# A change to a kernel

A Trainium2 kernel in raw Bass. Each change is traced through the code before it is run; then its result is given, and at the end why.

## The inputs

The reference program's inputs, by name, type and shape:

~~~text
x: float32 [8, 512, 512]
ctx_1024: float32 [8, 512, 512]
mask_1x1xSxS2_ik0: int32 [1, 1, 512, 512]
L0_xattn_wq: float32 [512, 512]
L0_xattn_wk: float32 [512, 64]
L0_xattn_wv: float32 [512, 64]
L0_xattn_wo: float32 [512, 512]
L0_ffn_Wr: float32 [512, 8]
L0_ffn_Wg: float32 [8, 512, 256]
L0_ffn_Wu: float32 [8, 512, 256]
L0_ffn_Wd: float32 [8, 256, 512]
L0_ffn_Sg: float32 [512, 512]
L0_ffn_Su: float32 [512, 512]
L0_ffn_Sd: float32 [512, 512]
L0_ffn_expert_bias: float32 [8]
~~~

## The kernel

This version passes the check below. Parts that the changes do not touch are left out, as marked.

~~~python
import itertools
import math
from contextlib import ExitStack
import numpy as np
import concourse.bass as bass
from concourse import mybir
F32, F32R, I32, U32 = mybir.dt.float32, mybir.dt.float32r, mybir.dt.int32, mybir.dt.uint32
ALU = mybir.AluOpType
ACT = mybir.ActivationFunctionType
P = 128
B, L, D = 8, 512, 512
TOKENS = B * L
TILES = TOKENS // P
TT = L // P
DC = D // P
# ... lines 16 to 21 left out
E, F, FS = 8, 256, 512
FC = F // P
CW = 2 * F + D // FC
VISITS = (TOKENS * 2 + E * (P - 1)) // P
BLOCK = TT * P
BLOCKS = TOKENS // BLOCK
W_SLOTS, X_SLOTS, Y_SLOTS, XN_SLOTS = 4, 8, 3, 4
PAIRS_AHEAD, GATHERS = 4, 4
COLUMNS = 6
SLOTS = E * TOKENS + (VISITS + 1) * P
# ... lines 32 to 37 left out
def tables(nc):
# ... lines 39 to 47 left out
    selector = np.zeros((DC, 32, E), np.float32)
    selector[:, 0:E] = np.eye(E)
    def constant(name, array):
        return nc.inline_tensor(array.astype(np.float32), name=name).ap()
    return dict(
# ... lines 53 to 56 left out
        columns=constant("c_columns", np.concatenate([np.arange(P)[:, None], np.tile(np.arange(E), (P, 1))], 1)),
        selector=constant("c_selector", selector.reshape(P, E)),
# ... lines 59 to 61 left out
def attention_phase(nc, k, x_rows, ctx_rows, mask, wq, wk, wv, wo, x2_rows):
    with ExitStack() as ctx:
# ... lines 64 to 69 left out
        half = sb("half", [P, 1])
# ... lines 71 to 73 left out
        wq_hi, wq_lo = sb("wq_hi", [P, DC, D], F32R), sb("wq_lo", [P, DC, D], F32R)
        wo_hi, wo_lo = sb("wo_hi", [P, DC, D], F32R), sb("wo_lo", [P, DC, D], F32R)
        wkv = sb("wkv", [P, DC, 2 * KV])
        x_in, ctx_in, x_res = sb("x_in", [P, 2, D]), sb("ctx_in", [P, 2, D]), sb("x_res", [P, 2, D])
# ... lines 78 to 101 left out
        names = "const_in kv_in wq_in wo_in mask_in wq_rounded wo_rounded weights_split consts_ready half_ready bias_ready ctx_used "
# ... lines 103 to 108 left out
        s = {n: ctx.enter_context(nc.semaphore("a_" + n)) for n in names.split()}
        x_loaded, ctx_loaded, res_loaded, stored = (
            [ctx.enter_context(nc.semaphore(f"a_{n}{i}")) for i in range(2)] for n in ("x_in", "ctx_in", "x_res", "stored"))
        STATS, XN, XT, Q, KT, WO = ({slot: t for t, slot in enumerate(slots)} for slots in (
# ... lines 113 to 123 left out
        def weigh_steps(part, h):
            g = h // GH - 1
            if g == -1:
                return [(g, c) for c in range(TT)] if h == 0 and part != "first" else [None] * TT
            return {0: [None, (g, 0), None, (g, 1)], 1: [None, (g, 2), None, (g, 3)]}.get(h % GH, [None] * TT)
        def scale_slot(part, h):
            if h == 1 and part != "first":
                return -1
            return h // GH - 1 if h % GH == 2 and h > GH else None
        def turns(first, last):
            order = []
            for h in range(H):
                if h % GH == 0 and not (first and h == 0):
# ... lines 137 to 139 left out
                if h % GH == 1 and not (first and h == 1):
                    order.append(("spread", h // GH - 1))
                if h in WO and not first:
# ... lines 143 to 157 left out
        orders = {"start": start, "first": turns(True, False), "middle": turns(False, False), "last": turns(False, True),
                  "end": [("inverse", -1), ("spread", -1)] + [("wo", t) for t in range(TT)]}
        before = {"first": "start", "middle": "middle", "last": "middle", "end": "last"}
        assert len(orders["middle"]) % 2 == 0 and orders["first"][-2:] == orders["middle"][-2:]
        bank_of_first = {"middle": 0, "last": 0, "first": len(orders["first"]) % 2, "end": len(orders["last"]) % 2}
        bank_of_first["start"] = (bank_of_first["first"] + len(start)) % 2
        def bank(part, kind, i):
            return psum[:, 6 + (bank_of_first[part] + orders[part].index((kind, i))) % 2, :]
        KINDS = {"xT": (TT, 1, "xT_split"), "ctxT": (TT, 1, "ctxT_ready"), "q": (TT, 1, "q_rotated"), "kv": (TT, 1, "kv_read"),
                 "kT": (TT, 1, "kT_ready"), "qT": (H, 0, "qT_ready"), "inverse": (HG, 0, "inverseT_ready"),
                 "spread": (HG, 0, "spread_ready"), "wo": (TT, -1, "x2_ready")}
        def upto(b, kind, i):
            per, ahead, _ = KINDS[kind]
            return b * per + (ahead * per + i + 1)
# ... lines 172 to 174 left out
        def bodies(eng, body):
            body("start", -1, 1)
            body("first", 0, 0)
# ... lines 178 to 182 left out
        with nc.Block() as block:
            @block.sync
            def _(sp):
                for i in range(2):
                    sp.sem_inc(stored[i], 16)
                def load_tile(b, t):
                    wait_count(sp, s["xn_ready"], b * TT + (TT + t - 1))
                    sp.dma_start(x_in[:, t % 2], x_rows[b * TT + (TT + t)]).then_inc(x_loaded[t % 2], 16)
# ... lines 191 to 194 left out
                def store(b, t):
                    sp.wait_ge(s["x2_ready"], b * TT + (t - TT + 1))
                    sp.dma_start(x2_rows[b * TT + (t - TT)], x2[:, t % 2]).then_inc(stored[t % 2], 16)
                def body(part, b, par):
                    if part == "start":
                        for dst, src in ((ident, k["ident"]), (pick_raw, k["pick"]), (rope_q, k["rope_q"]), (rope_k, k["rope_k"])):
                            sp.dma_start(dst[:], src).then_inc(s["const_in"], 16)
# ... lines 202 to 229 left out
            def _(pool):
                def inverse_root(b, t):
                    pool.wait_ge(s["moments_ready"], upto(b, "xT", t))
                    nc.gpsimd.tensor_tensor(rstd[:], moments[:, 1:2], half[:], ALU.pow).then_inc(s["rstd_ready"], 1)
# ... lines 234 to 264 left out
                def body(part, b, par):
                    if part == "start":
                        nc.gpsimd.memset(half[:], -0.5).then_inc(s["half_ready"], 1)
                        pool.wait_ge(s["half_ready"], 1)
# ... lines 269 to 373 left out
            def _(pe):
                pe.wait_ge(s["consts_ready"], 2)
# ... lines 376 to 473 left out
                def body(part, b, par):
# ... lines 475 to 503 left out
                    for h in range(H):
# ... lines 505 to 524 left out
                        if h % GH == 1 and not (part == "first" and h == 1):
# ... lines 526 to 542 left out
            def _(dve):
                def moments_of(b, t):
                    n = upto(b, "xT", t)
                    dve.wait_ge(x_loaded[t % 2], b * 32 + (48 + 16 * (t // 2)))
                    nc.vector.bn_stats(stats[:], x_in[:, t % 2]).then_inc(s["stats_ready"], 1)
                    dve.wait_ge(s["stats_ready"], n)
                    alone(dve, s["passed"])
                    wait_count(dve, s["xn_ready"], n - 1)
                    alone(dve, s["passed"])
                    nc.vector.bn_aggr(moments[:], stats[:]).then_inc(s["aggregated"], 1)
                    dve.wait_ge(s["aggregated"], n)
                    nc.vector.tensor_scalar(moments[:, 1:2], moments[:, 1:2], EPS, None, ALU.add).then_inc(s["moments_ready"], 1)
                def normalise(b, t):
                    n = upto(b, "xT", t)
                    dve.wait_ge(s["rstd_ready"], n)
                    wait_count(dve, s["xT_rounded"], n - 1)
                    nc.vector.tensor_scalar(xn[:], x_in[:, t % 2], moments[:, 0:1], rstd[:, 0:1], ALU.subtract, ALU.mult).then_inc(s["xn_ready"], 1)
                def x_low(part, b, t):
                    dve.wait_ge(s["xT_rounded"], upto(b, "xT", t))
                    nc.vector.tensor_tensor(xT_lo[:, t % 2], bank(part, "xT", t), xT_hi[:, t % 2].bitcast(F32), ALU.subtract).then_inc(s["xT_split"], 1)
                def rotate(src, table, t, heads, cos_part, sin_part):
                    halves = src.rearrange("p (h r d) -> p h r d", h=heads, r=2)
                    cos = table[:, t, 0].unsqueeze(1).broadcast_to([P, heads, DK])
                    sin = table[:, t, 1].rearrange("p (r d) -> p r d", r=2)
                    nc.vector.tensor_tensor(cos_part[:].rearrange("p (h d) -> p h d", h=heads), src.rearrange("p (h d) -> p h d", h=heads), cos, ALU.mult)
                    out = sin_part[:].rearrange("p (h r d) -> p h r d", h=heads, r=2)
                    nc.vector.tensor_tensor(out[:, :, 0], halves[:, :, 1], sin[:, 0].unsqueeze(1).broadcast_to([P, heads, DK // 2]), ALU.mult)
                    return nc.vector.tensor_tensor(out[:, :, 1], halves[:, :, 0], sin[:, 1].unsqueeze(1).broadcast_to([P, heads, DK // 2]), ALU.mult)
# ... lines 571 to 616 left out
                def body(part, b, par):
                    if part == "start":
                        dve.wait_ge(s["const_in"], 64)
                        nc.vector.tensor_copy(ident_r[:], ident[:]).then_inc(s["consts_ready"], 1)
                        nc.vector.tensor_copy(pick[:], pick_raw[:]).then_inc(s["consts_ready"], 1)
                        moments_of(b, 0)
                        normalise(b, 0)
                        dve.wait_ge(s["wq_rounded"], 1)
                        nc.vector.tensor_tensor(wq_lo[:], probs[:, 0], wq_hi[:].bitcast(F32), ALU.subtract).then_inc(s["weights_split"], 1)
                        x_low(part, b, 0)
                        moments_of(b, 1)
                        normalise(b, 1)
                        for t in range(TT):
# ... lines 630 to 636 left out
                            if t + 1 < TT:
                                x_low(part, b, t + 1)
                            turned_k(part, b, par, t)
                            if t + 2 < TT:
                                moments_of(b, t + 2)
                                normalise(b, t + 2)
# ... lines 643 to 653 left out
                    for h in range(H):
                        if h - 1 in WO and part != "first":
# ... lines 656 to 660 left out
                        if h in XT and part != "last":
                            x_low(part, b, XT[h])
# ... lines 663 to 677 left out
                        if h in XN and part != "last":
                            normalise(b, XN[h])
                        if h in STATS and part != "last":
                            moments_of(b, STATS[h])
                bodies(dve, body)
def ffn_phase(nc, k, x2_rows, xn_rows, out_rows, xn_all, out_all, wr, sg, su, sd, expert_bias, wg, wu, wd, pairs, halves, tile_table):
    with ExitStack() as ctx:
# ... lines 685 to 691 left out
        def sem(name):
            return ctx.enter_context(nc.semaphore("b_" + name))
        base = where[0]
        SLOT, MATRIX = 2 * DC * CW * 4, DC * D * 4
        w = put("w", [P, W_SLOTS, 2, DC, CW], F32R)
        raw = put("raw", [P, 3, DC, D], at=base)
        (sg_hi, sg_lo), (su_hi, su_lo), (sd_hi, sd_lo) = (
            [put(f"{n}_{part}", [P, DC, D], F32R, at=base + SLOT + MATRIX * (2 * i + q)) for q, part in enumerate(("hi", "lo"))]
            for i, n in enumerate(("sg", "su", "sd")))
        slot3 = base + 3 * SLOT
        act_half, hidden = put("act_half", [P, 2, BLOCK], at=slot3), put("hidden", [P, 2, BLOCK], at=slot3 + 8 * BLOCK)
        hT_hi, hT_lo = (put(f"hT_{part}", [P, FS // P, BLOCK], F32R, at=slot3 + 16 * BLOCK + MATRIX * q) for q, part in enumerate(("hi", "lo")))
        turned = where[0]
        xT = put("xT", [P, DC, BLOCK])
        xT_half = put("xT_half", [P, 2, 2, DC, BLOCK], F32R)
# ... lines 707 to 710 left out
        x_in, xn, rows = put("x_in", [P, 2 * TT, D]), put("xn", [P, XN_SLOTS, D]), put("rows", [P, X_SLOTS, D])
# ... lines 712 to 717 left out
        columns, selector, router_bias = put("columns", [P, 1 + E]), put("selector", [P, E]), put("router_bias", [P, E])
        router_raw, router = put("router_raw", [P, DC, E]), put("router", [P, DC, 32])
        stats, moments, rstd = put("stats", [P, 6]), put("moments", [P, 2, 2]), put("rstd", [P, 2])
        half = put("half", [P, 1])
        logits, best, best_at, best_f = put("logits", [P, TT, E]), put("best", [P, TT, E]), put("best_at", [P, TT, E], U32), put("best_f", [P, TT, 2])
        chosen, picked, prefix = put("chosen", [P, 2, TT, E]), put("picked", [P, TT, E]), put("prefix", [P, TT + 1, E])
        junk, place, slot_f = put("junk", [P, 2, TT, E]), put("place", [P, 2, TT]), put("slot_f", [P, TT, 2])
        gap, e_gap, gate_sum, gates = put("gap", [P, TT]), put("e_gap", [P, TT]), put("gate_sum", [P, TT]), put("gates", [P, TT, 2])
        token, slot, pair = put("token", [P, TT]), put("slot", [P, 2, TT, 2], I32), put("pair", [P, 2, TT, 2, 2], I32)
        counts_i, n_tiles, ends = put("counts_i", [P, 2, E], I32), put("n_tiles", [P, 2, E]), put("ends", [P, 2, 2, E])
        before, table_f, table = put("before", [P, 2, E]), put("table_f", [P, COLUMNS]), put("table", [P, COLUMNS], I32)
        psum = ctx.enter_context(nc.psum_tensor("b_psum", [P, 8, 512], F32))
        XT, GATE, UP, DOWN, VOTES, SMALL = 0, 2, 3, 4, 6, 7
        GATE_UP, HT = 2, 6
        LOGITS, RANK, COUNTS = slice(0, TT * E), slice(64, 64 + TT * E), slice(96, 96 + E)
        names = "const_in ident_in wr_in bias_in raw_in0 raw_in1 raw_in2 rounded split sd_split consts_ready half_ready router_clear cleared clear_ready slots_clear "
        names += "moments_ready rstd_ready xn_ready xT_filled xT_copied xT_rounded xT_split gate_filled squashed gated up_filled hid_ready h_rounded h_split down_filled acc_ready "
        names += "part_filled part_copied logits_filled gap_ready e_gap_ready picked_ready rank_filled pair_ready vec_step pool_step passed "
        names += "w_ready table_ready table_out table_in "
        names += "v_w_in v_w_there v_xT_filled v_xT_rounded v_xT_split v_gate_filled v_squashed v_gated v_hidden_ready v_hT_filled v_hT_rounded "
        names += "v_hT_split v_down_filled v_y_ready"
        s = {n: sem(n) for n in names.split()}
        x_loaded, acc_stored, xn_stored = ([sem(f"{n}{i}") for i in range(TT)] for n in ("x_in", "acc_stored", "xn_stored"))
        scattered, added, w_loaded, w_stored = ([sem(f"{n}{i}") for i in range(2)] for n in ("scattered", "added", "w_in", "w_stored"))
        rows_in = [sem(f"rows_in{i}") for i in range(GATHERS)]
        pair_in = [sem(f"pair_in{i}") for i in range(PAIRS_AHEAD)]
        PER_EXPERT = 2 * 16
        stacked = halves.rearrange("(e c) i p n -> e i p c n", c=DC)
# ... lines 746 to 752 stand in the diff
                def load_x(j, t):
                    sp.dma_start(x_in[:, TT * (j % 2) + t], x2_rows[TT * j + t]).then_inc(x_loaded[t], 16)
                def store_xn(n):
                    sp.wait_ge(s["xn_ready"], n + 1)
                    sp.dma_start(xn_rows[n], xn[:, n % XN_SLOTS]).then_inc(xn_stored[n % XN_SLOTS], 16)
                def store_out(j, t):
                    sp.wait_ge(s["acc_ready"], TT * j + t + 1)
                    sp.dma_start(out_rows[TT * j + t], x_in[:, TT * (j % 2) + t]).then_inc(acc_stored[t], 16)
                wd_quarters = wd.rearrange("e f d -> e (f d)").rearrange("e (p c d) -> e c p d", p=P, c=DC)
                def load_piece(n):
                    i = n % 2
                    sp.dma_start(w_raw[:, i, 0:F], wg.rearrange("e (c p) f -> (e c) p f", p=P)[n]).then_inc(w_loaded[i], 16)
                    sp.dma_start(w_raw[:, i, F:2 * F], wu.rearrange("e (c p) f -> (e c) p f", p=P)[n]).then_inc(w_loaded[i], 16)
                    sp.dma_start(w_raw[:, i, 2 * F:CW], wd_quarters[n // DC, n % DC]).then_inc(w_loaded[i], 16)
                def store_piece(n):
                    sp.wait_ge(s["w_ready"], n + 1)
                    sp.dma_start(halves[n, 0], w_hi[:, n % 2].bitcast(F32)).then_inc(w_stored[n % 2], 16)
                    sp.dma_start(halves[n, 1], w_lo[:, n % 2].bitcast(F32)).then_inc(w_stored[n % 2], 16)
                    if n + 2 < E * DC:
                        load_piece(n + 2)
                for t in range(TT):
                    load_x(0, t)
                sp.dma_start(ident[:], k["ident"]).then_inc(s["ident_in"], 16)
                sp.dma_start(router_raw[:], wr.rearrange("(c p) n -> p c n", p=P)).then_inc(s["wr_in"], 16)
# ... lines 777 to 804 stand in the diff
                    row = sp.value_load(entry(n, 1), min_val=0, max_val=SLOTS - P)
                    sp.dma_start(pairs_sb[:, n:n + 1], pairs[bass.ds(row, P)].unsqueeze(1)).then_inc(pair_in[n % PAIRS_AHEAD], 16)
                def load_weights(r):
                    expert = sp.value_load(entry(r, 5), min_val=0, max_val=E - 1)
# ... lines 809 to 815 left out
                for i in range(2):
                    sp.wait_ge(w_stored[i], 32 * E * DC // 2)
                sp.wait_ge(s["split"], 2)
                sp.wait_ge(s["sd_split"], 1)
# ... lines 820 to 826 left out
                for i in range(2):
                    sp.wait_ge(scattered[i], 16 * 2 * TT * BLOCKS // 2)
# ... lines 829 to 831 left out
                for t in range(TT):
                    store_out(BLOCKS - 1, t)
# ... lines 834 to 842 left out
                for r in range(W_SLOTS, E):
# ... lines 844 to 846 left out
            def _(pool):
                def inverse_root(n):
                    pool.wait_ge(s["moments_ready"], n + 1)
                    nc.gpsimd.tensor_tensor(rstd[:, n % 2:n % 2 + 1], moments[:, n % 2, 1:2], half[:], ALU.pow).then_inc(s["rstd_ready"], 1)
                def split_piece(n):
                    pool.wait_ge(w_loaded[n % 2], 48 * (n // 2 + 1))
                    if n >= 2:
                        pool.wait_ge(w_stored[n % 2], 32 * (n // 2))
                    nc.gpsimd.tensor_copy(w_hi[:, n % 2], w_raw[:, n % 2]).then_inc(s["pool_step"], 1)
                    pool.wait_ge(s["pool_step"], n + 1)
                    nc.gpsimd.tensor_tensor(w_lo[:, n % 2], w_raw[:, n % 2], w_hi[:, n % 2].bitcast(F32), ALU.subtract).then_inc(s["w_ready"], 1)
                def scatter(j, t):
                    if t == 0:
                        pool.wait_ge(s["pair_ready"], j + 1)
                    if j == 0 and t == 0:
                        pool.wait_ge(s["slots_clear"], 16)
                    alone(pool, s["passed"])
                    for i in range(2):
                        pool.indirect_dma_start(out=pairs, out_offset=bass.IndirectOffsetOnAxis(ap=slot[:, j % 2, t, i:i + 1], axis=0),
                                                in_=pair[:, j % 2, t, i], in_offset=None).then_inc(scattered[j % 2], 16)
                nc.gpsimd.memset(half[:], -0.5).then_inc(s["half_ready"], 1)
                nc.gpsimd.memset(router[:], 0.0).then_inc(s["router_clear"], 1)
                pool.wait_ge(s["half_ready"], 1)
                inverse_root(0)
                nc.gpsimd.memset(unused[:, :, 0], NO_TOKEN).then_inc(s["clear_ready"], 1)
                inverse_root(1)
                nc.gpsimd.memset(unused[:, :, 1], 0).then_inc(s["clear_ready"], 1)
                inverse_root(2)
                inverse_root(3)
                pool.wait_ge(s["rounded"], 3)
                nc.gpsimd.tensor_tensor(sd_lo[:], raw[:, 2], sd_hi[:].bitcast(F32), ALU.subtract).then_inc(s["sd_split"], 1)
                inverse_root(TT)
                nc.gpsimd.memset(rows[:], 0.0).then_inc(s["cleared"], 1)
                for j in range(BLOCKS - 1):
# ... lines 881 to 893 stand in the diff
                        for t in range(1, TT):
                            inverse_root(TT + t)
                        for t in range(TT):
                            scatter(0, t)
                        for n in pieces:
                            split_piece(n)
                for t in range(TT):
                    scatter(BLOCKS - 1, t)
                pool.wait_ge(s["cleared"], 1)
                pool.wait_ge(s["table_in"], 16)
                for i in range(XN_SLOTS):
                    pool.wait_ge(xn_stored[i], 16 * TILES // XN_SLOTS)
                def fetch(n):
                    pool.wait_ge(pair_in[n % PAIRS_AHEAD], 16 * (n // PAIRS_AHEAD) + 16)
                    if n >= GATHERS:
                        pool.wait_ge(rows_in[n % GATHERS], 16 * (n // GATHERS))
# ... lines 910 to 912 left out
                    pool.indirect_dma_start(out=rows[:, n % X_SLOTS], out_offset=None, in_=xn_all, in_offset=bass.IndirectOffsetOnAxis(ap=pairs_sb[:, n, 0:1], axis=0),
                                            bounds_check=TOKENS - 1, oob_is_err=False).then_inc(rows_in[n % GATHERS], 16)
                def give(n):
# ... lines 916 to 918 left out
                    if n == 0:
                        for t in range(TT):
                            pool.wait_ge(acc_stored[t], 16 * BLOCKS)
# ... lines 922 to 932 left out
                    if n + X_SLOTS < VISITS:
                        fetch(n + X_SLOTS)
                    give(n)
                for i in range(2):
# ... lines 937 to 943 stand in the diff
                    nc.scalar.activation(hi[:], raw[:, i], ACT.Copy).then_inc(s["rounded"], 1)
                def x_copy(n):
                    j, t = n // TT, n % TT
                    act.wait_ge(s["xT_filled"], n + 1)
                    if t == 0 and j > 0:
                        act.wait_ge(s["part_filled"], j)
                        act.wait_ge(s["xT_split"], TT * j)
                    nc.scalar.activation(xT[:, :, P * t:P * (t + 1)], psum[:, XT + n % 2].rearrange("p (c k) -> p c k", c=DC), ACT.Copy).then_inc(s["xT_copied"], 1)
                def x_high(n):
                    j, t = n // TT, n % TT
                    act.wait_ge(s["xT_copied"], n + 1)
                    if t == 0 and j >= 2:
                        act.wait_ge(s["up_filled"], TT * (j - 1))
                    nc.scalar.activation(xT_half[:, j % 2, 0, :, P * t:P * (t + 1)], xT[:, :, P * t:P * (t + 1)], ACT.Copy).then_inc(s["xT_rounded"], 1)
# ... lines 958 to 970 left out
                    act.wait_ge(s["part_filled"], j + 1)
                    if j > 0:
                        act.wait_ge(s["logits_filled"], j)
                    nc.scalar.activation(part_sb[:], psum[:, VOTES], ACT.Copy).then_inc(s["part_copied"], 1)
# ... lines 975 to 985 stand in the diff
                x_copy(3)
                x_high(3)
                copy_part(0)
                round_weights(sd_hi, 2)
                for j in range(BLOCKS):
                    for f in range(TT):
# ... lines 992 to 998 stand in the diff
                            copy_part(j + 1)
                        h_high(j, f)
                    if j + 1 < BLOCKS:
                        route(j + 1)
# ... lines 1003 to 1033 left out
            def _(pe):
                def x_transposes(n):
                    pe.wait_ge(s["xn_ready"], n + 1)
                    if n >= 2:
                        pe.wait_ge(s["xT_copied"], n - 1)
                    for c in range(DC):
                        last = nc.tensor.transpose(psum[:, XT + n % 2, P * c:P * (c + 1)], xn[:, n % XN_SLOTS, P * c:P * (c + 1)], ident[:])
                    last.then_inc(s["xT_filled"], 1)
# ... lines 1042 to 1045 left out
                def across(j, f, out, hi, lo):
                    for c in range(DC):
                        mm = three(out, hi[:, c, P * f:P * (f + 1)], lo[:, c, P * f:P * (f + 1)], xT_half[:, j % 2, 0, c], xT_half[:, j % 2, 1, c], c == 0, c == DC - 1)
# ... lines 1049 to 1070 left out
                def votes(j):
# ... lines 1072 to 1074 left out
                    for c in range(DC):
                        mm = nc.tensor.matmul(psum[32 * c:32 * (c + 1), VOTES], router[:, c], xT[:, c], start=True, stop=True)
                    mm.then_inc(s["part_filled"], 1)
                def collect(j):
                    pe.wait_ge(s["part_copied"], j + 1)
                    for t in range(TT):
                        mm = nc.tensor.matmul(psum[:, SMALL, E * t:E * (t + 1)], part_sb[:, P * t:P * (t + 1)], selector[:], start=True, stop=True)
                    mm.then_inc(s["logits_filled"], 1)
                def rank(j):
# ... lines 1084 to 1088 left out
                    if j == BLOCKS - 1:
                        mm = nc.tensor.matmul(psum[:, SMALL, COUNTS], ones[:], prefix[:, TT], start=True, stop=True)
                    mm.then_inc(s["rank_filled"], 1)
                def v_x_transposes(n):
# ... lines 1093 to 1097 left out
                    for c in range(DC):
                        last = nc.tensor.transpose(psum[:, XT + n % 2, P * c:P * (c + 1)], rows[:, n % X_SLOTS, P * c:P * (c + 1)], ident[:])
# ... lines 1100 to 1102 left out
                def weights_of(n):
                    pe.wait_ge(s["v_w_there"], pe.value_load(entry(n, 0), min_val=1, max_val=E))
                def half_of(at, i, c, first, last):
                    return w[:, bass.ds(at, 1), i, c, first:last]
                def gate_up(n, at):
# ... lines 1108 to 1113 left out
                    for c in range(DC):
                        mm = three(psum[:, GATE_UP + n % 2], vT_hi[:, n % 2, P * c:P * (c + 1)], vT_lo[:, n % 2, P * c:P * (c + 1)],
                                   half_of(at, 0, c, 0, 2 * F), half_of(at, 1, c, 0, 2 * F), c == 0, c == DC - 1)
# ... lines 1117 to 1135 left out
                pe.wait_ge(s["ident_in"], 16)
                for t in range(TT):
                    x_transposes(t)
                pe.wait_ge(s["consts_ready"], 1)
                votes(0)
                pe.wait_ge(s["split"], 1)
                for j in range(BLOCKS):
                    for f in range(TT):
                        gate(j, f)
                        if j == 0 and f == 0:
                            pe.wait_ge(s["const_in"], 64)
                            collect(0)
# ... lines 1148 to 1157 stand in the diff
                    if j == 0:
                        pe.wait_ge(s["sd_split"], 1)
                    for t in range(TT):
                        down(j, t)
                        if t == 0 and j + 1 < BLOCKS:
                            collect(j + 1)
                        if j == BLOCKS - 1 and t in (1, 2):
                            v_x_transposes(t - 1)
                    if j + 1 < BLOCKS:
# ... lines 1167 to 1184 left out
            @block.vector
            def _(dve):
                count = [0]
                def then(ins):
                    count[0] += 1
                    ins.then_inc(s["vec_step"], 1)
                    dve.wait_ge(s["vec_step"], count[0])
                def moments_of(n):
                    dve.wait_ge(x_loaded[n % TT], 16 * (n // TT + 1))
                    then(nc.vector.bn_stats(stats[:], x_in[:, n % (2 * TT)]))
                    then(nc.vector.bn_aggr(moments[:, n % 2], stats[:]))
                    nc.vector.tensor_scalar(moments[:, n % 2, 1:2], moments[:, n % 2, 1:2], EPS, None, ALU.add).then_inc(s["moments_ready"], 1)
                def normalise(n):
                    dve.wait_ge(s["rstd_ready"], n + 1)
                    if n >= XN_SLOTS:
                        dve.wait_ge(xn_stored[n % XN_SLOTS], 16 * (n // XN_SLOTS))
                        dve.wait_ge(s["xT_filled"], n - XN_SLOTS + 1)
                    nc.vector.tensor_scalar(xn[:, n % XN_SLOTS], x_in[:, n % (2 * TT)], moments[:, n % 2, 0:1], rstd[:, n % 2:n % 2 + 1],
                                            ALU.subtract, ALU.mult).then_inc(s["xn_ready"], 1)
                def x_low(n):
                    j, t = n // TT, n % TT
                    dve.wait_ge(s["xT_rounded"], n + 1)
                    nc.vector.tensor_tensor(xT_half[:, j % 2, 1, :, P * t:P * (t + 1)], xT[:, :, P * t:P * (t + 1)],
                                            xT_half[:, j % 2, 0, :, P * t:P * (t + 1)].bitcast(F32), ALU.subtract).then_inc(s["xT_split"], 1)
                def split_weights(lo, hi, i):
                    dve.wait_ge(s["rounded"], i + 1)
                    nc.vector.tensor_tensor(lo[:], raw[:, i], hi[:].bitcast(F32), ALU.subtract).then_inc(s["split"], 1)
# ... lines 1212 to 1226 left out
                def add(j, t):
                    n = TT * j + t
                    x = x_in[:, TT * (j % 2) + t]
# ... lines 1230 to 1233 left out
                def choose(j):
                    dve.wait_ge(s["logits_filled"], j + 1)
                    then(nc.vector.tensor_tensor(logits[:], by_expert(psum[:, SMALL, LOGITS]), router_bias[:].unsqueeze(1).broadcast_to([P, TT, E]), ALU.add))
# ... lines 1237 to 1244 left out
                    numbers = columns[:, 1:1 + E].unsqueeze(1).broadcast_to([P, TT, E])
                    nc.vector.tensor_tensor(chosen[:, 0], numbers, best_f[:, :, 0:1].broadcast_to([P, TT, E]), ALU.is_equal)
                    then(nc.vector.tensor_tensor(chosen[:, 1], numbers, best_f[:, :, 1:2].broadcast_to([P, TT, E]), ALU.is_equal))
# ... lines 1248 to 1252 left out
                def assign(j):
# ... lines 1254 to 1265 left out
                    nc.vector.tensor_copy(pair[:, j % 2, :, :, 0], token[:].unsqueeze(2).broadcast_to([P, TT, 2]))
                    then(nc.vector.tensor_copy(pair[:, j % 2, :, :, 1].bitcast(F32), gates[:]))
                    nc.vector.tensor_scalar(token[:], token[:], float(BLOCK), None, ALU.add).then_inc(s["pair_ready"], 1)
                def tiles_of_experts():
# ... lines 1270 to 1274 left out
                    then(nc.vector.memset(n_tiles[:, 1, 0:E:E - 1], 1.0))
                    then(nc.vector.tensor_copy(ends[:, 0], n_tiles[:]))
                    for src, shift in enumerate((1, 2, 4)):
                        src %= 2
                        then(nc.vector.tensor_copy(ends[:, 1 - src, :, 0:shift], ends[:, src, :, 0:shift]))
                        then(nc.vector.tensor_tensor(ends[:, 1 - src, :, shift:E], ends[:, src, :, shift:E], ends[:, src, :, 0:E - shift], ALU.add))
                def visits_of_experts():
                    then(nc.vector.tensor_scalar(before[:, 0], ends[:, 1, 0], columns[:, 0:1], None, ALU.is_le))
                    then(nc.vector.tensor_tensor_reduce(before[:, 1, 0:E - 1], before[:, 0, 0:E - 1], n_tiles[:, 0, 0:E - 1], 1.0, 0.0, ALU.mult, ALU.add, table_f[:, 4:5]))
                    then(nc.vector.tensor_tensor_reduce(before[:, 1, 0:E - 1], before[:, 0, 0:E - 1], n_tiles[:, 1, 0:E - 1], 1.0, 0.0, ALU.mult, ALU.add, table_f[:, 2:3]))
                    then(nc.vector.tensor_reduce(table_f[:, 0:1], before[:, 0, 0:E - 1], mybir.AxisListType.X, ALU.add))
                    then(nc.vector.tensor_tensor(table_f[:, 1:2], columns[:, 0:1], table_f[:, 4:5], ALU.subtract))
                    then(nc.vector.tensor_scalar(table_f[:, 1:2], table_f[:, 1:2], float(P), None, ALU.mult))
                    then(nc.vector.scalar_tensor_tensor(table_f[:, 1:2], table_f[:, 0:1], float(TOKENS), table_f[:, 1:2], ALU.mult, ALU.add))
                    then(nc.vector.tensor_scalar(table_f[:, 0:1], table_f[:, 2:3], 1.0, None, ALU.add))
                    then(nc.vector.scalar_tensor_tensor(table_f[:, 4:5], columns[:, 0:1], -1.0, table_f[:, 4:5], ALU.add, ALU.max))
                def ring_of_experts():
                    then(nc.vector.tensor_scalar(before[:, 0], ends[:, 1, 1], columns[:, 0:1], None, ALU.is_le))
                    then(nc.vector.tensor_scalar(n_tiles[:, 0, E - 1:E], ends[:, 1, 0, E - 2:E - 1], -1.0, float(VISITS), ALU.mult, ALU.add))
                    then(nc.vector.tensor_reduce(table_f[:, 5:6], before[:, 0], mybir.AxisListType.X, ALU.add))
                    then(nc.vector.tensor_scalar(table_f[:, 5:6], table_f[:, 5:6], float(E - 1), None, ALU.min))
# ... lines 1296 to 1315 left out
                moments_of(0)
                moments_of(1)
                normalise(0)
                moments_of(2)
                normalise(1)
                x_low(0)
                moments_of(3)
                normalise(2)
                x_low(1)
                normalise(3)
                split_weights(sg_lo, sg_hi, 0)
                x_low(2)
                dve.wait_ge(s["router_clear"], 1)
                dve.wait_ge(s["wr_in"], 16)
                nc.vector.tensor_copy(router[:, :, 0:E], router_raw[:]).then_inc(s["consts_ready"], 1)
                x_low(3)
                split_weights(su_lo, su_hi, 1)
                dve.wait_ge(s["const_in"], 64)
                dve.wait_ge(s["bias_in"], 16)
                nc.vector.memset(prefix[:], 0.0)
                for t in range(TT):
                    nc.vector.tensor_scalar(token[:, t:t + 1], columns[:, 0:1], float(P * t), None, ALU.add)
                for j in range(BLOCKS):
# ... lines 1339 to 1365 stand in the diff
                        if t == 0 and ahead:
                            choose(j + 1)
                        if not ahead and t in (1, 2):
                            v_x_low(t - 1)
# ... lines 1370 to 1374 left out
def build(nc, x, ctx, mask, wq, wk, wv, wo, wr, wg, wu, wd, sg, su, sd, expert_bias, out):
    def scratch(name, shape, dt=F32):
        return nc.dram_tensor(name, shape, dt, kind="Internal").ap()
    def tiles(rows):
        return rows.rearrange("(t p) d -> t p d", p=P)
    x2, xn = scratch("x2_rows", (TOKENS, D)), scratch("xn_rows", (TOKENS, D))
    halves = scratch("w_halves", (E * DC, 2, P, CW))
# ... lines 1382 to 1385 left out
    ffn_phase(nc, k, tiles(x2), tiles(xn), tiles(out_rows), xn, out_rows, wr, sg, su, sd, expert_bias, wg, wu, wd, pairs, halves, tile_table)
_INS = ["x", "ctx_1024", "mask_1x1xSxS2_ik0"] + [f"L0_xattn_{n}" for n in ("wq", "wk", "wv", "wo")]
_INS += [f"L0_ffn_{n}" for n in ("Wr", "Wg", "Wu", "Wd", "Sg", "Su", "Sd", "expert_bias")]
def kernel(**inputs):
    import numpy as _np
    import concourse.bacc as _bacc
    from concourse import mybir as _mybir
    from concourse.bass_utils import run_bass_kernel_spmd as _run
# ... lines 1394 to 1402 left out
~~~

## The check

Each version is built for the chip and then run in the instruction-level simulator with its race detector on. The run must end, and the outputs must be finite and agree with the reference within bounds. A version can fail by a data race, a semaphore race, a deadlock, NaN or inf, wrong values, a read of memory that it has not written, or a refusal by the build. The simulator fills memory that was never written with NaN and refuses most reads of bytes that still belong to an earlier tile.

## Change 1, to the kernel above

~~~diff
--- before.py
+++ after.py
@@ -746,7 +746,7 @@
         def entry(n, column):
             return table_row[0:1, COLUMNS * n + column:COLUMNS * n + column + 1]
         def pieces_of(j):
-            return range(min(5 * j, E * DC), min(5 * j + 5, E * DC))
+            return range(max(5 * j - 2, 0), min(5 * j + 3, E * DC))
         with nc.Block() as block:
             @block.sync
             def _(sp):
@@ -777,28 +777,30 @@
                 for dst, src in ((tri, k["tri"]), (ones, k["ones"]), (columns, k["columns"]), (selector, k["selector"])):
                     sp.dma_start(dst[:], src).then_inc(s["const_in"], 16)
                 sp.dma_start(router_bias[:], expert_bias.rearrange("(a e) -> a e", a=1).broadcast_to([P, E])).then_inc(s["bias_in"], 16)
+                load_piece(0)
+                load_piece(1)
+                for t in range(TT):
+                    load_x(1, t)
                 for t in range(TT):
                     store_xn(t)
                 sp.wait_ge(s["clear_ready"], 2)
                 sp.dma_start(pairs.rearrange("(p s) w -> p s w", p=P), unused[:]).then_inc(s["slots_clear"], 16)
-                load_piece(0)
-                load_piece(1)
-                pieces = iter(range(E * DC))
                 for j in range(BLOCKS - 1):
-                    for t in range(TT):
-                        if j > 0:
+                    if j > 0:
+                        for t in range(TT):
                             sp.wait_ge(acc_stored[t], 16 * j)
-                        load_x(j + 1, t)
+                            load_x(j + 1, t)
                     for t in range(TT):
                         store_xn(TT * (j + 1) + t)
-                        if t != 2 and (j > 0 or t == 3):
-                            for n in itertools.islice(pieces, 1):
-                                store_piece(n)
+                        if j > 0 and t != 2:
+                            store_piece(5 * j - 3 + min(t, 2))
                     for t in range(TT):
-                        if t < 2:
-                            for n in itertools.islice(pieces, 1):
-                                store_piece(n)
+                        if j > 0 and t < 2:
+                            store_piece(5 * j + t)
                         store_out(j, t)
+                    if j == 0:
+                        store_piece(0)
+                        store_piece(1)
                 def load_pairs(n):
                     if n >= PAIRS_AHEAD:
                         sp.wait_ge(pair_in[n % PAIRS_AHEAD], 16 * (n // PAIRS_AHEAD))
@@ -881,13 +883,14 @@
                     pieces = list(pieces_of(j))
                     if j > 0:
                         inverse_root(TT * (j + 1))
-                        for t in range(TT):
-                            scatter(j, t)
-                            if t % 2 == 1:
-                                inverse_root(TT * (j + 1) + t // 2 + 1)
-                        for n in pieces[0:1]:
-                            split_piece(n)
+                        scatter(j, 0)
+                        inverse_root(TT * (j + 1) + 1)
+                        split_piece(pieces[0])
+                        inverse_root(TT * (j + 1) + 2)
+                        scatter(j, 1)
                         inverse_root(TT * (j + 1) + 3)
+                        scatter(j, 2)
+                        scatter(j, 3)
                         for n in pieces[1:]:
                             split_piece(n)
                     else:
@@ -937,7 +940,7 @@
                     pool.wait_ge(added[i], 16 * ((VISITS + 1 - i) // 2))
             @block.scalar
             def _(act):
-                for i, src in enumerate((sg, su, sd)):
+                def load_raw(src, i):
                     act.dma_start(raw[:, i], src.rearrange("(c p) n -> p c n", p=P)).then_inc(s[f"raw_in{i}"], 16)
                 def round_weights(hi, i):
                     act.wait_ge(s[f"raw_in{i}"], 16)
@@ -975,11 +978,14 @@
                 def route(j):
                     act.wait_ge(s["gap_ready"], j + 1)
                     nc.scalar.activation(e_gap[:], gap[:], ACT.Exp).then_inc(s["e_gap_ready"], 1)
+                load_raw(sg, 0)
                 x_copy(0)
+                load_raw(su, 1)
                 x_high(0)
+                x_copy(1)
+                load_raw(sd, 2)
+                x_high(1)
                 round_weights(sg_hi, 0)
-                x_copy(1)
-                x_high(1)
                 x_copy(2)
                 x_high(2)
                 round_weights(su_hi, 1)
@@ -992,7 +998,10 @@
                         squash(j, f)
                         if j == 0 and f == 0:
                             route(0)
-                        if j + 1 < BLOCKS:
+                        if f > 0 and j + 1 < BLOCKS:
+                            if f == 1:
+                                x_copy(TT * (j + 1))
+                                x_high(TT * (j + 1))
                             x_copy(TT * (j + 1) + f)
                             x_high(TT * (j + 1) + f)
                         if f == TT - 1 and j + 1 < BLOCKS:
@@ -1148,10 +1157,10 @@
                             pe.wait_ge(s["split"], 2)
                         if j == 0 and f == 1:
                             rank(0)
-                        if f == TT - 1 and j + 1 < BLOCKS:
-                            x_transposes(TT * (j + 1) + f)
+                        if f in (1, TT - 1) and j + 1 < BLOCKS:
+                            x_transposes(TT * (j + 1) + f // 2 * 3)
                         up(j, f)
-                        if f < TT - 1 and j + 1 < BLOCKS:
+                        if f in (1, 2) and j + 1 < BLOCKS:
                             x_transposes(TT * (j + 1) + f)
                     if j + 1 < BLOCKS:
                         votes(j + 1)
@@ -1339,27 +1348,33 @@
                     ahead = j + 1 < BLOCKS
                     if j > 0:
                         assign(j)
-                    if ahead:
-                        moments_of(TT * (j + 1))
+                    first = TT * (j + 1)
                     for f in range(TT):
-                        if f > 0 and ahead:
-                            x_low(TT * (j + 1) + f - 1)
-                        if f > 0 and ahead:
-                            normalise(TT * (j + 1) + f)
                         gated(j, f)
                         if j == 0 and f == 0:
                             choose(0)
-                        if f == 0 and ahead:
-                            normalise(TT * (j + 1))
-                        if f + 1 < TT and ahead:
-                            moments_of(TT * (j + 1) + f + 1)
-                        if not ahead and f < 3:
-                            (tiles_of_experts, visits_of_experts, ring_of_experts)[f]()
+                        if ahead and f == 0:
+                            moments_of(first)
+                        if ahead and f in (1, 2):
+                            x_low(first + f - 1)
+                            normalise(first + f)
+                        if ahead and f == 2:
+                            moments_of(first + 3)
+                        if ahead and f == 3:
+                            x_low(first + 2)
+                        if not ahead and f < 2:
+                            (tiles_of_experts, ring_of_experts)[f]()
                         make_hidden(j, f)
                         if j == 0 and f == 1:
                             assign(0)
-                        if f == TT - 1 and ahead:
-                            x_low(TT * (j + 1) + f)
+                        if ahead and f in (0, 2):
+                            normalise(first + f // 2 * 3)
+                        if ahead and f < 2:
+                            moments_of(first + f + 1)
+                        if ahead and f == 3:
+                            x_low(first + 3)
+                        if not ahead and f == 0:
+                            visits_of_experts()
                         h_low(j, f)
                     for t in range(TT):
                         add(j, t)
~~~

### Trace

1. Hunks in order.
- `pieces_of` shifts the split ranges.
- SP: `load_piece(0)`, `load_piece(1)` and all four `load_x(1, t)` move ahead of the first `store_xn`. Later loads are guarded by `acc_stored`, and `store_piece` indices become explicit.
- Pool: scatters, inverse roots and the first split are interleaved differently for j > 0.
- ACT: the raw weight loads are spread between x copies. The look-ahead copies move from f = 0..3 to f = 1, 1, 2, 3.
- PE: `x_transposes` move to f = 1 (before and after `up`), f = 2 (after) and f = 3 (before), in banks XT and XT+1.
- DVE: moments, normalise and x_low are rearranged. In the last block `ring_of_experts` precedes `visits_of_experts`.

2. Do the pieces cover 0..31 once? Pool: j=0 gives 0..2, j=1 gives 3..7, j=2 gives 8..12, and j=6 gives 28..31. SP: j=0 stores 0 and 1. For j=1, `5 * j - 3 + min(t, 2)` with t = 0, 1, 3 gives 2, 3, 4, and `5 * j + t` gives 5, 6. For j=6 they are 27, 28, 29, 30, 31. Both sides cover 32 pieces in increasing order.

3. Can SP and Pool block each other? Piece 2 on Pool needs `load_piece(2)`, issued by `store_piece(0)` after the four `store_out(0, t)`. Those need block 0's adds. Before piece 2, Pool has already given `sd_split`, roots 4..7 and the block 0 scatters, so block 0 can finish.
At j=2, Pool's first split is piece 8. Its load comes from `store_piece(6)` in SP's j=1 pass, which needs w_ready 7, and Pool reaches that in its own j=1. SP's `store_piece(7)` needs piece 7, also from Pool's j=1. `store_piece(8)` follows `store_xn(13)`, and Pool splits 8 after root 13 and before root 14. No cycle appears in those waits. At j=6, pieces 28..31 follow the same pattern.

4. Buffer overwrite by the early x load: `x_in[:, TT * (j % 2) + t]` with j=1 is slots 4..7, while block 0 uses 0..3. The bytes do not overlap. For j=1, block 2 goes to slots 0..3 after `acc_stored[t]` reaches 16, and so after block 0's store. The data slots close.

5. The semaphore is a separate matter. Which increments can meet block 0's wait? `load_x` ends in `.then_inc(x_loaded[t], 16)`, and `x_loaded[t]` is indexed by t only. `load_x(0, t)` and `load_x(1, t)` therefore both increment the same semaphore.
The consumer is `dve.wait_ge(x_loaded[n % TT], 16 * (n // TT + 1))`. For n=0 it waits for 16, and for n=4 it waits for 32.

6. What used to separate the two loads? Before the change, `load_x(1, t)` stood after `store_xn(0..3)`. Each of those waits `s["xn_ready"], n + 1`, so SP passed xn_ready 4 first. `normalise(3)` on DVE follows `moments_of(0..3)`, so every wait for 16 had been passed before any second increment could start.

7. What separates them now? The SP sequence after the `load_x(0, t)` loop is: the ident DMA, the router_raw DMA, four const DMAs, the bias DMA, six DMAs from `load_piece(0)` and `load_piece(1)`, then `load_x(1, t)`. `load_piece` contains no wait, and neither do the other printed lines. The first `wait_ge` comes later, in `store_xn(0)`. Both loads of each t can be in flight together.

8. Does one queue order them? The Trainium skill's DMA page says completion is not FIFO per issuing engine. It also says that two DMAs in flight on one semaphore can satisfy a count before the first has landed, because the second's engine completions fill in. With both in flight, x_loaded[0] may reach 16 with, say, 12 increments from block 0 and 4 from block 1. `bn_stats` would then read `x_in[:, 0]` with part of it not landed. The many DMAs in between make this less likely in time, but they impose no order. The wait at 16 can be met by different increments.

9. Could another wait rescue it? `moments_of(0)` has only the x_loaded wait before its read. `load_x(1, t)` waits on nothing that DVE produces. The rest of the kernel does keep this discipline: `load_pairs` waits `pair_in[n % PAIRS_AHEAD]` before reusing it, `fetch` waits `rows_in`, and `split_piece` waits `w_stored` before w_ready releases the next store. The fault stands for all four t.

10. The early weight loads: `load_piece(0)` and `(1)` use w_loaded[0] and w_loaded[1] separately, with a full 48 awaited each. The placement of `w_raw` and `unused` is in lines left out, so overlap cannot be judged.

11. PE, ACT and DVE around the look-ahead, at j=0. DVE: `moments_of(4)`, `make_hidden(0,0)`, `normalise(4)`, `moments_of(5)`. PE at f=1 transposes tile 4 before `up`. ACT at f=1 runs squash, then copy 4 and high 4. DVE at f=1 runs x_low(4) and normalise(5), and PE transposes tile 5 after `up(0,1)`. ACT's copy 5 comes after that. At f=2 tile 6 follows `up`. At f=3 tile 7 precedes `up`, with normalise(7) done after `make_hidden(0,2)`. The XT banks alternate, guarded by `pe.wait_ge(s["xT_copied"], n - 1)`. No cycle shows in the printed waits.

12. rstd ring: root n writes slot n % 2 after moments n. DVE runs normalise(first) before moments(first+2), and normalise(first+1) before moments(first+3). The two-slot reuse closes.

13. Last block order: `ring_of_experts` writes before[:, 0], n_tiles[:, 0, E-1] and column 5. `visits_of_experts` rewrites before[:, 0], reads only n_tiles 0:E-1 and fills columns 0, 1, 2 and 4. Each step is wrapped in `then`, so the swap is value-neutral.

14. ACT raw loads: each has its own raw_in{i} and precedes its `round_weights`. sd is issued after x_copy(1), which needs only xn and PE. This part is harmless.

15. Weighing: one fault was found, and it sits at the start of the FFN phase in program structure rather than depending on data. Two unordered DMAs increment x_loaded[t] while DVE waits for 16. A detector that examines which increments can meet a wait should report a semaphore race. The stale read that could follow is only a possible consequence and ranks below it. The remaining doubt is whether the detector treats same-queue DMAs as ordered. The forecast is a semaphore race on x_loaded.

Verdict before the run: it fails with a semaphore race (chance of passing: 10 in 100).

### Result

The version failed with a semaphore race.

~~~text
SemaphoreRace: SP (I-8913) increments semaphore 226:b_x_in0 from 16 to 32 and is not ordered after DVE (I-25036)'s wait for it >= 16, which can be met by SP (I-8896) (incremented it to 16) and also by this update: on hardware the wait may pass after either.
~~~

## Trying a fix

Steps 5 to 7 found it. `b_x_in0` is `x_loaded[0]`: I-8896 is `load_x(0, 0)`, I-8913 is `load_x(1, 0)`, and I-25036 is the wait in `moments_of(0)`. Each second load needs its predecessor's completion counted first; other semaphores would add an unneeded dependence on DVE.

~~~diff
--- before.py
+++ after.py
@@ -781,4 +781,5 @@
                 load_piece(1)
                 for t in range(TT):
+                    sp.wait_ge(x_loaded[t], 16)
                     load_x(1, t)
                 for t in range(TT):
~~~

SP now issues `load_x(1, t)` only after `x_loaded[t]` has reached 16, so its increments come after all those that DVE's wait counts. The four semaphores are all covered. The wait needs only the load already issued by SP, so it adds no cycle, and the early loads still precede `store_xn(0)`. Later loads follow `acc_stored`, hence the adds and earlier moments. The main risk is a hidden second fault in the reordered look-ahead or left-out buffer placement. Chance of passing: 86 in 100.

The patched version passed the check.

The pass confirms the cause, and the patch cures the fault; the patched version was not run on a chip. The patch gives up having both loads of one `t` in flight together. The try's "needs its predecessor's completion counted first" is too strong: ordering after DVE's wait would also do. "Other semaphores would add an unneeded dependence on DVE" is false of separate load semaphores per `x_in` slot, which need no DVE wait.

## Why change 1 failed

A wait for at least a count is safe from an increment that it did not count if that increment comes after the wait, or after the increments that the wait counted. Otherwise, as the Trainium skill's DMA page explains, completions of two DMAs in flight can mix in one count. The passing kernel had the first order, through SP's `store_xn(0)` to `store_xn(3)`; the patch supplies the second.

The race could make `bn_stats` read stale data on a chip: that page reports partitions read stale on trn2 where two DMAs in flight shared one semaphore.

The trace in hindsight. Steps 5 to 9 decided it. The message also settles step 15's doubt, since the checker does not take these DMAs from one issuing engine as ordered.

Steps 1 and 13 misread the order in the last block. `visits_of_experts` runs at f = 0 after `make_hidden`, and `ring_of_experts` runs at f = 1, so visits still precedes ring and there is no swap. Whether such a swap would be value-neutral, as step 13 says, is not shown by the printed lines, since lines 1296 to 1315 are left out and may hold more of `ring_of_experts`. This has no bearing on the race. Step 10 left open the placement of `w_raw` and `unused`, which is in left-out lines. The patched version keeps the early piece loads and passed, so the check found no conflict there.

To carry over. When a DMA load is moved ahead of waits on its issuing engine, check whether those waits kept its increment behind the consumer's wait for the previous load on the same semaphore. If they did, keep the increment behind that wait or behind the increments that the wait counts, or give the load a semaphore of its own. Separate destination buffers alone do not remove the race while both loads count on one semaphore without such an order.
